# A change to a kernel

A Trainium2 kernel in raw Bass. Each change is traced through the code before it is run; then its result is given, and at the end why.

## The inputs

The reference program's inputs, by name, type and shape:

~~~text
r_input_ids: int32 [2048, 50]
r_input_mask: int32 [2048, 50]
L0_rec_emb_table: float32 [12501, 128]
L0_rec_gru_kernel: float32 [128, 384]
L0_rec_gru_rec_kernel: float32 [128, 384]
L0_rec_gru_bias: float32 [2, 384]
~~~

## The kernel

This version passes the check below.

~~~python
from contextlib import ExitStack
from dataclasses import dataclass
import concourse.bass as bass
from concourse import mybir
F32 = mybir.dt.float32
F32R = mybir.dt.float32r
I32 = mybir.dt.int32
U32 = mybir.dt.uint32
ALU = mybir.AluOpType
ACT = mybir.ActivationFunctionType
AX = mybir.AxisListType
P = 128
LANE = 512
HALF = LANE // 2
LANES = 4
CHUNK = 512
BANK = 512
BIG = 1.0e30
HUGE = 3.0e38
COPIES = 128
@dataclass
class Block:
    lane: int
    c0: int
    width: int
    t: int
    prev: int
    slots: list
    uses: list
    freed: int
    split: bool = False
    parts: int = 0
    vocab: int = -1
    front: range = range(0)
    behind: range = range(0)
    early: bool = False
@dataclass
class Pair:
    tile: int
    v0: int
    width: int
    parts: int
def schedule(T):
    a, b = [(lane, 0, HALF) for lane in range(LANES)], [(lane, HALF, HALF) for lane in range(LANES)]
    order = [a[0], a[1], b[0], b[1]] * T
    second = len(order)
    order += [a[2], b[2], a[3], a[2], b[2], b[3]] * (T // 2)
    third = len(order)
    order += [a[3], b[3]] * (T - T // 2)
    def units(g):
        if g < second:
            return 0, 0, False
        return 1, int(g >= third or (g - second) % 3 == 2), False
    return order, second, units, [range(0, 4), range(4, 6), range(6, 8)]
def plan(T, chunks):
    order, split_from, units, groups = schedule(T)
    RING = 8
    taken = [0] * (2 * LANES)
    latest = [-1] * (2 * LANES)
    filled, user = [0] * RING, [-1] * RING
    blocks, place = [], 0
    for g, (lane, c0, width) in enumerate(order):
        halves = range(2 * lane + c0 // HALF, 2 * lane + (c0 + width) // HALF)
        t = taken[halves[0]]
        assert all(taken[h] == t for h in halves)
        slots = [(place + i) % RING for i in range(len(halves))]
        place += len(halves)
        freed = max(user[s] for s in slots)
        for s in slots:
            filled[s] += 1
            user[s] = g
        blocks.append(Block(lane, c0, width, t, max(latest[h] for h in halves), slots, [filled[s] for s in slots], freed))
        blocks[g].split = g >= split_from and t > 0
        for h in halves:
            taken[h] += 1
            latest[h] = g
    assert all(n == T for n in taken)
    follower, parts = [None] * (2 * LANES), 0
    wanted = [False] * len(blocks)
    for g in reversed(range(len(blocks))):
        b = blocks[g]
        for h in range(2 * b.lane + b.c0 // HALF, 2 * b.lane + (b.c0 + b.width) // HALF):
            if follower[h] is None or blocks[follower[h]].split:
                wanted[g] = True
            follower[h] = g
    for g, b in enumerate(blocks):
        if wanted[g]:
            parts += 1
            b.parts = parts
    for i in range(len(chunks)):
        blocks[4 * i].vocab = i
    unit = 0
    for g, b in enumerate(blocks):
        front, behind, b.early = units(g)
        b.front, b.behind = range(unit, unit + front), range(unit + front, unit + front + behind)
        unit += front + behind
    assert unit % 2 == 0
    pairs = []
    for group in groups:
        for i, (v0, width) in enumerate(chunks):
            for h in group:
                parts = blocks[latest[h]].parts if i == 0 else 0
                for b in blocks:
                    if 2 * len(pairs) in (*b.front, *b.behind):
                        assert blocks.index(b) > max(latest[h], 4 * len(chunks) - 4)
                pairs.append(Pair(2 * h, v0, width, parts))
    assert len(pairs) == 2 * LANES * len(chunks)
    return blocks, pairs, unit // 2
def gru_logits(nc, ids, mask, emb, w_in, w_rec, bias, out):
    B, T = ids.shape
    V, H = emb.shape
    G = 3 * H
    NT = B // P
    TPL = LANE // P
    SETS = 2
    FULL = V // CHUNK
    REST = V - FULL * CHUNK
    TPC = CHUNK // P
    VP = V + V % 2
    SLOTS = 4
    STORES = 4
    PUTS = 4
    UPP = 2
    WHOLE = [(j, P) for j in range(TPC)]
    RAGGED = [(j, min(P, REST - j * P)) for j in range((REST + P - 1) // P)]
    CHUNKS = [(FULL * CHUNK, REST)] + [(c * CHUNK, CHUNK) for c in range(FULL)]
    FREEZE = V + COPIES
    assert H == P and B == LANES * LANE and len(RAGGED) == 2
    blocks, pairs, BESIDE = plan(T, CHUNKS)
    table = nc.dram_tensor("gate_table", [FREEZE + 1, G], F32).ap()
    out_v = out.rearrange("(p n) v -> p n v", n=NT)
    with ExitStack() as ctx:
        def sb(name, shape, dt=F32):
            return ctx.enter_context(nc.sbuf_tensor(name, shape, dt))
        def psum(name, shape):
            return ctx.enter_context(nc.psum_tensor(name, shape, F32))
        def sem(name):
            return ctx.enter_context(nc.semaphore(name))
        ident = sb("ident", [P, P], F32R)
        w_in_sb = sb("w_in_sb", [P, G])
        w_in_hi = sb("w_in_hi", [P, G], F32R)
        w_in_lo = sb("w_in_lo", [P, G], F32R)
        w_rec_sb = sb("w_rec_sb", [P, G])
        w_rec_hi = sb("w_rec_hi", [P, G], F32R)
        w_rec_lo = sb("w_rec_lo", [P, G], F32R)
        bias_sb = sb("bias_sb", [P, 2, 3])
        zr_bias = sb("zr_bias", [P, 2])
        warm = sb("warm", [P, SETS])
        nan_row = sb("nan_row", [P, NT])
        index = sb("index", [P, NT, T], U32)
        gathered = sb("gathered", [P, STORES, TPC, G], F32R)
        state = sb("state", [P, LANES, LANE])
        state_hi = sb("state_hi", [P, LANES, LANE], F32R)
        state_lo = sb("state_lo", [P, LANES, LANE], F32R)
        table_rows = sb("table_rows", [P, STORES, TPC, G])
        emb_rows = sb("emb_rows", [P, SLOTS, TPC, H])
        embT_hi = sb("embT_hi", [P, VP], F32R)
        embT_lo = sb("embT_lo", [P, VP], F32R)
        logits = sb("logits", [P, PUTS * UPP, CHUNK])
        length = sb("length", [P, NT])
        last = sb("last", [P, NT])
        wrap = sb("wrap", [P, NT])
        bad = sb("bad", [P, NT])
        copy_int = sb("copy_int", [P, 1], I32)
        copy_f = sb("copy_f", [P, 1])
        steps_sb = table_rows[:].rearrange("p k n g -> p (k n g)")[:, 0:3 * SETS * LANE].rearrange("p (a b c) -> p a b c", a=3, b=SETS)
        r_sb, cand, kept = steps_sb[:, 0], steps_sb[:, 1], steps_sb[:, 2]
        rowsT_hi = state_hi[:, 2:4]
        rowsT_lo = state_lo[:, 2:4]
        freeze_row = state[0:1, 2, 0:G]
        scratch = logits[:].rearrange("p n v -> p (n v)")
        ids_sb = scratch[:, 0:NT * T].bitcast(I32)
        mask_sb = scratch[:, NT * T:2 * NT * T].bitcast(I32)
        row_f = scratch[:, 2 * NT * T:3 * NT * T]
        flag_f = scratch[:, 3 * NT * T:4 * NT * T]
        t_int = scratch[:, 4 * NT * T:(4 * NT + 1) * T].bitcast(I32)
        t_f32 = scratch[:, (4 * NT + 1) * T:(4 * NT + 2) * T]
        z_ps = psum("z_ps", [P, SETS, BANK])
        r_ps = psum("r_ps", [P, SETS, BANK])
        c_ps = psum("c_ps", [P, SETS, BANK])
        x_ps = psum("x_ps", [P, 2, CHUNK])
        s_ids = sem("s_ids")
        s_w_in = sem("s_w_in")
        s_small = sem("s_small")
        s_zeroed = sem("s_zeroed")
        s_ident = sem("s_ident")
        s_iota = sem("s_iota")
        s_bias = sem("s_bias")
        s_w_in_parts = sem("s_w_in_parts")
        s_w_rec_parts = sem("s_w_rec_parts")
        s_math = sem("s_math")
        s_freeze_row = sem("s_freeze_row")
        s_freeze_out = sem("s_freeze_out")
        s_copies = sem("s_copies")
        s_emb = [sem(f"s_emb{s}") for s in range(SLOTS)]
        s_rowsT_ps = sem("s_rowsT_ps")
        s_rowsT_hi = sem("s_rowsT_hi")
        s_rowsT_lo = sem("s_rowsT_lo")
        s_proj = sem("s_proj")
        s_proj_dve = sem("s_proj_dve")
        s_proj_act = sem("s_proj_act")
        s_table = [sem(f"s_table{k}") for k in range(STORES)]
        s_gather = [sem(f"s_gather{s}") for s in range(2 * STORES)]
        s_turned = sem("s_turned")
        s_rec = sem("s_rec")
        s_z_in = sem("s_z_in")
        s_r = sem("s_r")
        s_z = sem("s_z")
        s_scaled = sem("s_scaled")
        s_cand = sem("s_cand")
        s_kept = sem("s_kept")
        s_new = sem("s_new")
        s_start = sem("s_start")
        s_state = sem("s_state")
        s_state_hi = sem("s_state_hi")
        s_state_lo = sem("s_state_lo")
        s_rows = sem("s_rows")
        s_rowsT = sem("s_rowsT")
        s_hi = sem("s_hi")
        s_lo = sem("s_lo")
        s_unit = sem("s_unit")
        s_copied = [sem(f"s_copied{j}") for j in range(UPP)]
        s_out = [sem(f"s_out{p}") for p in range(PUTS)]
        def tiles_at(i):
            return RAGGED if i == 0 else WHOLE
        def width_at(i):
            return CHUNKS[i][1]
        def rows_at(rows, i):
            return rows[bass.ds(CHUNKS[i][0], CHUNK), :].rearrange("(p n) h -> p n h", n=TPC)
        def ragged_rows(j, m):
            return slice(FULL * CHUNK + j * P, FULL * CHUNK + j * P + m)
        def tiles_made(i):
            before = 0 if i == 0 else len(RAGGED) + TPC * (i - 1)
            return before, before // 2
        def stores_of(k, i):
            return len(range(k, i, STORES)) + (len(RAGGED) - 1 if k == 0 and i > 0 else 0)
        def tile_rows(slot, n):
            return gathered[:, slot // 2, 2 * (slot % 2) + n]
        def tiles_of(b):
            first = b.lane * TPL + b.c0 // P
            return [(n, b.slots[n // 2], n % 2, first + n) for n in range(b.width // P)]
        def chunk_rows(i):
            return emb[bass.ds(CHUNKS[i][0], CHUNK), :].rearrange("(n p) h -> p n h", p=P)
        block = ctx.enter_context(nc.Block())
        @block.sync
        def _(sp):
            sp.dma_start(w_in_sb[:], w_in).then_inc(s_w_in, 16)
            def load_rows(i):
                s = i % SLOTS
                if i == 0:
                    for j, m in RAGGED:
                        sp.dma_start(emb_rows[0:m, 0, j, :], emb[ragged_rows(j, m), :]).then_inc(s_emb[0], 16)
                else:
                    sp.dma_start(emb_rows[:, s], rows_at(emb, i)).then_inc(s_emb[s], 16)
            def store_rows(i):
                k = i % STORES
                sp.wait_ge(s_proj_dve, tiles_made(i + 1)[1])
                sp.wait_ge(s_proj_act, tiles_made(i + 1)[1])
                if i > 0:
                    sp.dma_start(rows_at(table, i), table_rows[:, k]).then_inc(s_table[k], 16)
                    return
                for j, m in RAGGED:
                    sp.dma_start(table[ragged_rows(j, m), :], table_rows[0:m, 0, j, :]).then_inc(s_table[0], 16)
                j, m = RAGGED[-1]
                last_row = table_rows[m - 1:m, 0, j, :].rearrange("p (a g) -> p a g", a=1)
                sp.dma_start(table[V:V + COPIES, :].rearrange("(a n) g -> a n g", a=1),
                             last_row.to_broadcast([1, COPIES, G])).then_inc(s_copies, 16)
            for i in range(SLOTS):
                load_rows(i)
            sp.dma_start(ids_sb, ids.rearrange("(p n) t -> p (n t)", n=NT)).then_inc(s_ids, 16)
            sp.dma_start(mask_sb, mask.rearrange("(p n) t -> p (n t)", n=NT)).then_inc(s_ids, 16)
            sp.dma_start(w_rec_sb[:], w_rec).then_inc(s_small, 16)
            with nc.allow_non_contiguous_dma(reason="768 words of bias, once"):
                for k in range(2):
                    sp.dma_start(bias_sb[:, k, :], bias[k].rearrange("(g p) -> p g", p=P)).then_inc(s_small, 16)
            sp.wait_ge(s_freeze_row, 2)
            sp.dma_start(table[FREEZE:FREEZE + 1, :], freeze_row).then_inc(s_freeze_out, 16)
            for i in range(len(CHUNKS)):
                if i + SLOTS < len(CHUNKS):
                    sp.wait_ge(s_rowsT_ps, i + 1)
                    load_rows(i + SLOTS)
                store_rows(i)
            sp.wait_ge(s_rowsT_ps, len(CHUNKS))
            for j, m in RAGGED:
                sp.dma_start(emb_rows[0:m, 0, j, :], emb[ragged_rows(j, m), :]).then_inc(s_rows, 16)
            for i in range(1, len(CHUNKS)):
                sp.wait_ge(s_rowsT, i)
                sp.dma_start(emb_rows[:, 0], chunk_rows(i)).then_inc(s_rows, 16)
            for u, pair in enumerate(pairs):
                p = u % PUTS
                for j in range(UPP):
                    sp.wait_ge(s_copied[j], u + 1)
                sp.dma_start(out_v[:, pair.tile:pair.tile + UPP, bass.ds(pair.v0, pair.width)],
                             logits[:, p * UPP:(p + 1) * UPP, 0:pair.width]).then_inc(s_out[p], 16)
            for p in range(PUTS):
                sp.wait_ge(s_out[p], 16 * len(range(p, len(pairs), PUTS)))
        @block.gpsimd
        def _(pool):
            nc.gpsimd.memset(ident[:].bitcast(F32), 0.0).then_inc(s_zeroed, 1)
            nc.gpsimd.iota(t_int, pattern=[[1, T]], base=0, channel_multiplier=0).then_inc(s_iota, 1)
            nc.gpsimd.iota(copy_int[:], pattern=[[0, 1]], base=1, channel_multiplier=1).then_inc(s_iota, 1)
            pool.wait_ge(s_zeroed, 1)
            nc.gpsimd.affine_select(out=ident[:], in_=ident[:].bitcast(F32), compare_op=ALU.not_equal, fill=1.0, base=0,
                                    pattern=[[-1, P]], channel_multiplier=1).then_inc(s_ident, 1)
            if VP > V:
                nc.gpsimd.memset(embT_hi[:, V:VP].bitcast(F32), 0.0)
                nc.gpsimd.memset(embT_lo[:, V:VP].bitcast(F32), 0.0)
            for lane in range(2):
                nc.gpsimd.memset(state[:, lane], 0.0).then_inc(s_start, 1)
            for k in range(STORES):
                pool.wait_ge(s_table[k], 16 * stores_of(k, len(CHUNKS)))
            pool.wait_ge(s_freeze_out, 16)
            pool.wait_ge(s_copies, 16)
            pool.wait_ge(s_math, MATH_STEPS)
            for b in blocks:
                if b.freed >= 0:
                    pool.wait_ge(s_turned, b.freed + 1)
                for _, slot, n, tile in tiles_of(b):
                    nc.gpsimd.indirect_dma_start(
                        tile_rows(slot, n).bitcast(F32), None, table,
                        bass.IndirectOffsetOnAxis(ap=index[:, tile, b.t:b.t + 1], axis=0)).then_inc(s_gather[slot], 16)
        @block.tensor
        def _(pe):
            pe.wait_ge(s_ident, 1)
            def turn_rows(bank, slot, tiles):
                for j, m in tiles:
                    turned = nc.tensor.transpose(x_ps[:, bank, j * P:j * P + m], emb_rows[0:m, slot, j, :],
                                                 ident[0:m, 0:m].bitcast(F32))
                return turned
            def transpose_rows(i):
                pe.wait_ge(s_emb[i % SLOTS], 16 * (len(range(i % SLOTS, i + 1, SLOTS)) + (i % SLOTS == 0) * (len(RAGGED) - 1)))
                if i >= 2:
                    pe.wait_ge(s_rowsT_lo, i - 1)
                turn_rows(i % 2, i % SLOTS, tiles_at(i)).then_inc(s_rowsT_ps, 1)
            def project(i):
                pe.wait_ge(s_rowsT_lo, i + 1)
                for j, m in tiles_at(i):
                    if i > 0 and j < len(tiles_at(i - 1)):
                        pe.wait_ge((s_proj_dve, s_proj_act)[j % 2], tiles_made(i - 1)[1] + j // 2 + 1)
                    bank = (z_ps, r_ps)[j // 2][0:m, j % 2, 0:G]
                    high = rowsT_hi[:, i % 2, j * P:j * P + m]
                    low = rowsT_lo[:, i % 2, j * P:j * P + m]
                    nc.tensor.matmul(bank, high, w_in_hi[:], start=True, stop=False)
                    nc.tensor.matmul(bank, high, w_in_lo[:], start=False, stop=False)
                    nc.tensor.matmul(bank, low, w_in_hi[:], start=False, stop=True).then_inc(s_proj, 1)
            transpose_rows(0)
            transpose_rows(1)
            pe.wait_ge(s_w_in_parts, 2)
            for i in range(len(CHUNKS)):
                project(i)
                if i + 2 < len(CHUNKS):
                    transpose_rows(i + 2)
            pe.wait_ge(s_small, 16 * 3)
            pe.wait_ge(s_w_rec_parts, 2)
            pe.wait_ge(s_proj_dve, tiles_made(len(CHUNKS))[1])
            pe.wait_ge(s_proj_act, tiles_made(len(CHUNKS))[1])
            def add_rows(bank, b, gate, first):
                for n, slot, k, _ in tiles_of(b):
                    turned = nc.tensor.matmul(bank[:, n * P:(n + 1) * P].bitcast(F32R),
                                              tile_rows(slot, k)[:, gate * H:(gate + 1) * H],
                                              ident[:], is_transpose=True, start=(first and n == 0), stop=True,
                                              skip_group_check=True)
                return turned
            def add_state(bank, h, gate, first):
                return nc.tensor.matmul(bank, w_rec_sb[:, gate * H:(gate + 1) * H], h, start=first, stop=True,
                                        skip_group_check=True)
            def add_high(bank, high, gate, first):
                cols = slice(gate * H, (gate + 1) * H)
                nc.tensor.matmul(bank, w_rec_hi[:, cols], high, start=first, stop=True, skip_group_check=True)
                return nc.tensor.matmul(bank, w_rec_lo[:, cols], high, start=False, stop=True, skip_group_check=True)
            def add_low(bank, low, gate):
                return nc.tensor.matmul(bank, w_rec_hi[:, gate * H:(gate + 1) * H], low, start=False, stop=True,
                                        skip_group_check=True)
            def vocabulary(i):
                pe.wait_ge(s_rows, 16 * (len(RAGGED) + i))
                if i > 0:
                    pe.wait_ge(s_lo, i)
                turn_rows(0, 0, tiles_at(i)).then_inc(s_rowsT, 1)
            def unit(pair, j, bank):
                even = pair.width + pair.width % 2
                lane, n = (pair.tile + j) // TPL, (pair.tile + j) % TPL
                high = state_hi[:, lane, n * P:(n + 1) * P]
                low = state_lo[:, lane, n * P:(n + 1) * P]
                nc.tensor.matmul(bank[:, 0:even], high, embT_hi[:, bass.ds(pair.v0, even)], start=True, stop=False)
                nc.tensor.matmul(bank[:, 0:even], high, embT_lo[:, bass.ds(pair.v0, even)], start=False, stop=False)
                nc.tensor.matmul(bank[:, 0:even], low, embT_hi[:, bass.ds(pair.v0, even)],
                                 start=False, stop=True).then_inc(s_unit, 1)
            def unit_beside(w):
                u, j = w // UPP, w % UPP
                pair = pairs[u]
                if u == 0:
                    pe.wait_ge(s_lo, len(CHUNKS))
                else:
                    pe.wait_ge(s_copied[j], u)
                if pair.parts and j == 0:
                    pe.wait_ge(s_state_lo, pair.parts)
                unit(pair, j, x_ps[:, j])
            def step(g, b):
                h, high, low = (s[:, b.lane, b.c0:b.c0 + b.width] for s in (state, state_hi, state_lo))
                z_bank, r_bank, c_bank = (t[:, g % SETS, 0:b.width] for t in (z_ps, r_ps, c_ps))
                for slot, use in zip(b.slots, b.uses):
                    pe.wait_ge(s_gather[slot], 16 * 2 * use)
                pe.wait_ge(s_z, g + 1)
                add_rows(r_bank, b, 1, True)
                if b.t == 0:
                    pe.wait_ge(s_start, 2 if b.lane < 2 else 4)
                if g >= SETS:
                    pe.wait_ge(s_state, max(b.prev, g - SETS) + 1)
                if not b.split:
                    add_state(r_bank, h, 1, False).then_inc(s_rec, 1)
                    add_state(c_bank, h, 2, True).then_inc(s_rec, 1)
                    add_rows(z_bank, b, 0, True)
                    add_state(z_bank, h, 0, False).then_inc(s_z_in, 1)
                else:
                    pe.wait_ge(s_state_hi, blocks[b.prev].parts)
                    add_high(r_bank, high, 1, False)
                    add_high(c_bank, high, 2, True)
                    pe.wait_ge(s_state_lo, blocks[b.prev].parts)
                    add_low(r_bank, low, 1).then_inc(s_rec, 1)
                    add_low(c_bank, low, 2).then_inc(s_rec, 1)
                    add_rows(z_bank, b, 0, True)
                    add_high(z_bank, high, 0, False)
                    add_low(z_bank, low, 0).then_inc(s_z_in, 1)
                if b.vocab >= 0:
                    vocabulary(b.vocab)
                for w in b.front:
                    unit_beside(w)
                pe.wait_ge(s_scaled, g + 1)
                add_rows(c_bank, b, 2, False).then_inc(s_turned, 1)
                for w in b.behind:
                    unit_beside(w)
            for g, b in enumerate(blocks):
                step(g, b)
            for u in range(BESIDE, len(pairs)):
                i, pair = u - BESIDE, pairs[u]
                for j in range(UPP):
                    if i != 1:
                        pe.wait_ge(s_copied[j], u if i == 0 else u - 1)
                    if i == 1 and j == 0:
                        pe.wait_ge(s_state, len(blocks))
                    if pair.parts and j == 0:
                        pe.wait_ge(s_state_lo, pair.parts)
                    unit(pair, j, (x_ps, z_ps)[i % 2][:, j])
        @block.scalar
        def _(act):
            def table_high(i):
                act.wait_ge(s_rowsT_ps, i + 1)
                if i >= 2:
                    act.wait_ge(s_proj, tiles_made(i - 1)[0])
                nc.scalar.copy(rowsT_hi[:, i % 2, 0:width_at(i)], x_ps[:, i % 2, 0:width_at(i)]).then_inc(s_rowsT_hi, 1)
            def table_tiles(i):
                for j, m in tiles_at(i)[1::2]:
                    act.wait_ge(s_proj, tiles_made(i)[0] + j + 1)
                    if i >= STORES and j == 1:
                        act.wait_ge(s_table[i % STORES], 16 * stores_of(i % STORES, i))
                        if i == STORES:
                            act.wait_ge(s_copies, 16)
                    nc.scalar.copy(table_rows[0:m, i % STORES, j, :], (z_ps, r_ps)[j // 2][0:m, 1, 0:G]).then_inc(s_proj_act, 1)
            table_high(0)
            for i in range(len(CHUNKS)):
                if i + 1 < len(CHUNKS):
                    table_high(i + 1)
                table_tiles(i)
            act.wait_ge(s_bias, 1)
            for b in range(SETS):
                nc.scalar.activation(warm[:, b:b + 1], zr_bias[:, b:b + 1], ACT.Sigmoid).then_inc(s_z, 1)
            def high_part(i):
                v0, width = CHUNKS[i]
                act.wait_ge(s_rowsT, i + 1)
                nc.scalar.copy(embT_hi[:, bass.ds(v0, width)], x_ps[:, 0, 0:width]).then_inc(s_hi, 1)
            def copy_unit(u, j, bank):
                pair, p = pairs[u], u % PUTS
                act.wait_ge(s_unit, UPP * u + j + 1)
                if u >= PUTS:
                    act.wait_ge(s_out[p], 16 * (u // PUTS))
                nc.scalar.activation(logits[:, p * UPP + j, 0:pair.width], bank[:, 0:pair.width], ACT.Identity,
                                     bias=nan_row[:, pair.tile + j:pair.tile + j + 1]).then_inc(s_copied[j], 1)
            def gate(g, b):
                r, new = r_sb[:, g % SETS, 0:b.width], cand[:, g % SETS, 0:b.width]
                r_bank, z_bank, c_bank = (t[:, g % SETS, 0:b.width] for t in (r_ps, z_ps, c_ps))
                act.wait_ge(s_rec, 2 * g + 1)
                nc.scalar.activation(r, r_bank, ACT.Sigmoid, bias=zr_bias[:, 1:2]).then_inc(s_r, 1)
                act.wait_ge(s_z_in, g + 1)
                nc.scalar.activation(z_bank, z_bank, ACT.Sigmoid, bias=zr_bias[:, 0:1]).then_inc(s_z, 1)
                if b.vocab >= 0:
                    high_part(b.vocab)
                if b.early:
                    for w in b.front:
                        copy_unit(w // UPP, w % UPP, x_ps[:, w % UPP])
                act.wait_ge(s_turned, g + 1)
                nc.scalar.activation(new, c_bank, ACT.Tanh, bias=bias_sb[:, 0, 2:3]).then_inc(s_cand, 1)
                for w in (*(() if b.early else b.front), *b.behind):
                    copy_unit(w // UPP, w % UPP, x_ps[:, w % UPP])
            for g, b in enumerate(blocks):
                gate(g, b)
            for u in range(BESIDE, len(pairs)):
                copy_unit(u, 0, (x_ps, z_ps)[(u - BESIDE) % 2][:, 0])
        @block.vector
        def _(dve):
            nc.vector.memset(freeze_row[:, 0:H], BIG).then_inc(s_freeze_row, 1)
            nc.vector.memset(freeze_row[:, H:G], 0.0).then_inc(s_freeze_row, 1)
            def split(high, low, whole, s_parts):
                nc.vector.tensor_copy(high, whole).then_inc(s_parts, 1)
                dve.wait_ge(s_parts, 1)
                nc.vector.tensor_tensor(low, whole, high.bitcast(F32), ALU.subtract).then_inc(s_parts, 1)
            dve.wait_ge(s_w_in, 16)
            split(w_in_hi[:], w_in_lo[:], w_in_sb[:], s_w_in_parts)
            def table_low(i):
                dve.wait_ge(s_rowsT_hi, i + 1)
                k, width = i % 2, width_at(i)
                nc.vector.tensor_tensor(rowsT_lo[:, k, 0:width], x_ps[:, k, 0:width], rowsT_hi[:, k, 0:width].bitcast(F32),
                                        ALU.subtract).then_inc(s_rowsT_lo, 1)
            def table_tiles(i):
                for j, m in tiles_at(i)[0::2]:
                    dve.wait_ge(s_proj, tiles_made(i)[0] + j + 1)
                    if i >= STORES and j == 0:
                        dve.wait_ge(s_table[i % STORES], 16 * stores_of(i % STORES, i))
                        if i == STORES:
                            dve.wait_ge(s_copies, 16)
                    nc.vector.tensor_copy(table_rows[0:m, i % STORES, j, :], (z_ps, r_ps)[j // 2][0:m, 0, 0:G]).then_inc(s_proj_dve, 1)
            def weights():
                dve.wait_ge(s_small, 16 * 3)
                nc.vector.tensor_tensor(zr_bias[:], bias_sb[:, 0, 0:2], bias_sb[:, 1, 0:2], ALU.add).then_inc(s_bias, 1)
                split(w_rec_hi[:], w_rec_lo[:], w_rec_sb[:], s_w_rec_parts)
            steps = [0]
            def chained(ins):
                steps[0] += 1
                ins.then_inc(s_math, 1)
                dve.wait_ge(s_math, steps[0])
            def last_positions():
                dve.wait_ge(s_ids, 32)
                dve.wait_ge(s_iota, 2)
                chained(nc.vector.tensor_copy(copy_f[:], copy_int[:]))
                chained(nc.vector.tensor_reduce(length[:], mask_sb.rearrange("p (n t) -> p n t", t=T), AX.X, ALU.add))
                chained(nc.vector.tensor_scalar(length[:], length[:], -1.0, None, ALU.add))
                chained(nc.vector.tensor_scalar(wrap[:], length[:], 0.0, float(T), ALU.is_lt, ALU.mult))
                chained(nc.vector.tensor_tensor(last[:], length[:], wrap[:], ALU.add))
            def nan_rows():
                chained(nc.vector.tensor_scalar(bad[:], last[:], 0.0, None, ALU.is_lt))
                chained(nc.vector.tensor_scalar(wrap[:], last[:], float(T - 1), None, ALU.is_gt))
                chained(nc.vector.tensor_tensor(bad[:], bad[:], wrap[:], ALU.add))
                chained(nc.vector.tensor_scalar(bad[:], bad[:], HUGE, HUGE, ALU.mult, ALU.mult))
                chained(nc.vector.tensor_tensor(nan_row[:], bad[:], bad[:], ALU.subtract))
            def token_rows():
                chained(nc.vector.tensor_copy(row_f, ids_sb))
                chained(nc.vector.tensor_scalar(flag_f, row_f, 0.0, float(V), ALU.is_lt, ALU.mult))
                chained(nc.vector.tensor_tensor(row_f, row_f, flag_f, ALU.add))
                chained(nc.vector.tensor_scalar(flag_f, row_f, float(V - 1), copy_f[:, 0:1], ALU.is_gt, ALU.mult))
                chained(nc.vector.tensor_scalar(row_f, row_f, 0.0, float(V - 1), ALU.max, ALU.min))
                chained(nc.vector.tensor_tensor(row_f, row_f, flag_f, ALU.add))
            def behind_last():
                chained(nc.vector.tensor_copy(t_f32, t_int))
                chained(nc.vector.tensor_tensor(flag_f.rearrange("p (n t) -> p n t", t=T),
                                        t_f32.rearrange("p (a t) -> p a t", a=1).to_broadcast([P, NT, T]),
                                        last[:].rearrange("p (n a) -> p n a", a=1).to_broadcast([P, NT, T]), ALU.is_gt))
                chained(nc.vector.scalar_tensor_tensor(out=index[:].rearrange("p n t -> p (n t)"), in0=flag_f,
                                                       scalar=float(FREEZE), in1=row_f, op0=ALU.mult, op1=ALU.max))
            between = {1: weights, 2: last_positions, 3: nan_rows, 5: token_rows, 7: behind_last}
            table_low(0)
            for i in range(len(CHUNKS)):
                if i + 1 < len(CHUNKS):
                    table_low(i + 1)
                table_tiles(i)
                if i in between:
                    between[i]()
            assert steps[0] == MATH_STEPS
            def state_parts(g, b):
                h, high, low = (s[:, b.lane, b.c0:b.c0 + b.width] for s in (state, state_hi, state_lo))
                dve.wait_ge(s_state, g + 1)
                nc.vector.tensor_copy(high, h).then_inc(s_state_hi, 1)
                dve.wait_ge(s_state_hi, b.parts)
                nc.vector.tensor_tensor(low, h, high.bitcast(F32), ALU.subtract).then_inc(s_state_lo, 1)
            def low_part(i):
                v0, width = CHUNKS[i]
                dve.wait_ge(s_hi, i + 1)
                nc.vector.tensor_tensor(embT_lo[:, bass.ds(v0, width)], x_ps[:, 0, 0:width],
                                        embT_hi[:, bass.ds(v0, width)].bitcast(F32), ALU.subtract).then_inc(s_lo, 1)
            def update(g, b):
                h = state[:, b.lane, b.c0:b.c0 + b.width]
                z, r, new, kept_b, c_bank = (t[:, g % SETS, 0:b.width] for t in (z_ps, r_sb, cand, kept, c_ps))
                dve.wait_ge(s_rec, 2 * g + 2)
                dve.wait_ge(s_r, g + 1)
                nc.vector.scalar_tensor_tensor(out=c_bank, in0=c_bank, scalar=bias_sb[:, 1, 2:3], in1=r,
                                               op0=ALU.add, op1=ALU.mult).then_inc(s_scaled, 1)
                if g > 0 and blocks[g - 1].parts:
                    state_parts(g - 1, blocks[g - 1])
                dve.wait_ge(s_z, g + 1 + SETS)
                nc.vector.tensor_tensor(kept_b, z, h, ALU.mult).then_inc(s_kept, 1)
                if b.vocab >= 0:
                    low_part(b.vocab)
                dve.wait_ge(s_cand, g + 1)
                nc.vector.scalar_tensor_tensor(out=c_bank, in0=z, scalar=-1.0, in1=new, op0=ALU.add, op1=ALU.mult).then_inc(s_new, 1)
                dve.wait_ge(s_kept, g + 1)
                dve.wait_ge(s_new, g + 1)
                nc.vector.tensor_tensor(h, kept_b, c_bank, ALU.subtract).then_inc(s_state, 1)
            for g, b in enumerate(blocks):
                update(g, b)
                if g == 3:
                    for lane in range(2, 4):
                        nc.vector.memset(state[:, lane], 0.0).then_inc(s_start, 1)
            state_parts(len(blocks) - 1, blocks[-1])
            for u in range(BESIDE, len(pairs)):
                pair, p = pairs[u], u % PUTS
                dve.wait_ge(s_unit, UPP * u + 2)
                if u >= PUTS:
                    dve.wait_ge(s_out[p], 16 * (u // PUTS))
                nc.vector.tensor_scalar(logits[:, p * UPP + 1, 0:pair.width], (x_ps, z_ps)[(u - BESIDE) % 2][:, 1, 0:pair.width],
                                        nan_row[:, pair.tile + 1:pair.tile + 2], None, ALU.add).then_inc(s_copied[1], 1)
MATH_STEPS = 5 + 5 + 6 + 3
_INS = ['r_input_ids', 'r_input_mask', 'L0_rec_emb_table', 'L0_rec_gru_kernel', 'L0_rec_gru_rec_kernel',
        'L0_rec_gru_bias']
def kernel(**inputs):
    import numpy as _np
    import concourse.bacc as _bacc
    from concourse import mybir as _mybir
    from concourse.bass_utils import run_bass_kernel_spmd as _run
    nc = _bacc.Bacc("TRN2", target_bir_lowering=False, num_devices=1)
    arrays, args = {}, []
    for name in _INS:
        a = _np.ascontiguousarray(inputs[name])
        arrays[f"in_{name}_dram"] = a
        args.append(nc.dram_tensor(f"in_{name}_dram", a.shape, _mybir.dt.from_np(a.dtype), kind="ExternalInput").ap())
    shape = (inputs['r_input_ids'].shape[0], inputs['L0_rec_emb_table'].shape[0])
    args.append(nc.dram_tensor("out_0_dram", shape, F32, kind="ExternalOutput").ap())
    gru_logits(nc, *args)
    r = _run(nc, [arrays], core_ids=[0])
    return r.results[0]["out_0_dram"]
~~~

## The check

Each version is built for the chip and then run in the instruction-level simulator with its race detector on. The run must end, and the outputs must be finite and agree with the reference within bounds. A version can fail by a data race, a semaphore race, a deadlock, NaN or inf, wrong values, a read of memory that it has not written, or a refusal by the build. The simulator fills memory that was never written with NaN and refuses most reads of bytes that still belong to an earlier tile.

## Change 1, to the kernel above

~~~diff
--- before.py
+++ after.py
@@ -33,7 +33,7 @@
     vocab: int = -1
     front: range = range(0)
     behind: range = range(0)
-    early: bool = False
+    skewed: bool = False
 @dataclass
 class Pair:
     tile: int
@@ -49,11 +49,11 @@
     order += [a[3], b[3]] * (T - T // 2)
     def units(g):
         if g < second:
-            return 0, 0, False
-        return 1, int(g >= third or (g - second) % 3 == 2), False
-    return order, second, units, [range(0, 4), range(4, 6), range(6, 8)]
+            return 0, 0
+        return 1, int(g >= third or (g - second) % 3 == 2)
+    return order, second, third, units, [range(0, 4), range(4, 6), range(6, 8)]
 def plan(T, chunks):
-    order, split_from, units, groups = schedule(T)
+    order, split_from, skewed, units, groups = schedule(T)
     RING = 8
     taken = [0] * (2 * LANES)
     latest = [-1] * (2 * LANES)
@@ -91,7 +91,8 @@
         blocks[4 * i].vocab = i
     unit = 0
     for g, b in enumerate(blocks):
-        front, behind, b.early = units(g)
+        b.skewed = g < skewed
+        front, behind = units(g)
         b.front, b.behind = range(unit, unit + front), range(unit + front, unit + front + behind)
         unit += front + behind
     assert unit % 2 == 0
@@ -113,6 +114,7 @@
     NT = B // P
     TPL = LANE // P
     SETS = 2
+    CSETS = 3
     FULL = V // CHUNK
     REST = V - FULL * CHUNK
     TPC = CHUNK // P
@@ -176,8 +178,8 @@
         t_int = scratch[:, 4 * NT * T:(4 * NT + 1) * T].bitcast(I32)
         t_f32 = scratch[:, (4 * NT + 1) * T:(4 * NT + 2) * T]
         z_ps = psum("z_ps", [P, SETS, BANK])
-        r_ps = psum("r_ps", [P, SETS, BANK])
-        c_ps = psum("c_ps", [P, SETS, BANK])
+        r_ps = psum("r_ps", [P, BANK])
+        c_ps = psum("c_ps", [P, CSETS, BANK])
         x_ps = psum("x_ps", [P, 2, CHUNK])
         s_ids = sem("s_ids")
         s_w_in = sem("s_w_in")
@@ -221,6 +223,7 @@
         s_unit = sem("s_unit")
         s_copied = [sem(f"s_copied{j}") for j in range(UPP)]
         s_out = [sem(f"s_out{p}") for p in range(PUTS)]
+        table_banks = (z_ps[:, 0], z_ps[:, 1], r_ps[:], c_ps[:, 0])
         def tiles_at(i):
             return RAGGED if i == 0 else WHOLE
         def width_at(i):
@@ -337,7 +340,7 @@
                 for j, m in tiles_at(i):
                     if i > 0 and j < len(tiles_at(i - 1)):
                         pe.wait_ge((s_proj_dve, s_proj_act)[j % 2], tiles_made(i - 1)[1] + j // 2 + 1)
-                    bank = (z_ps, r_ps)[j // 2][0:m, j % 2, 0:G]
+                    bank = table_banks[j][0:m, 0:G]
                     high = rowsT_hi[:, i % 2, j * P:j * P + m]
                     low = rowsT_lo[:, i % 2, j * P:j * P + m]
                     nc.tensor.matmul(bank, high, w_in_hi[:], start=True, stop=False)
@@ -395,22 +398,23 @@
                 if pair.parts and j == 0:
                     pe.wait_ge(s_state_lo, pair.parts)
                 unit(pair, j, x_ps[:, j])
-            def step(g, b):
-                h, high, low = (s[:, b.lane, b.c0:b.c0 + b.width] for s in (state, state_hi, state_lo))
-                z_bank, r_bank, c_bank = (t[:, g % SETS, 0:b.width] for t in (z_ps, r_ps, c_ps))
+            def parts_of(b):
+                return (s[:, b.lane, b.c0:b.c0 + b.width] for s in (state, state_hi, state_lo))
+            def products(g, b):
+                h, high, low = parts_of(b)
+                r_bank, c_bank = r_ps[:, 0:b.width], c_ps[:, g % CSETS, 0:b.width]
                 for slot, use in zip(b.slots, b.uses):
                     pe.wait_ge(s_gather[slot], 16 * 2 * use)
-                pe.wait_ge(s_z, g + 1)
+                if g > 0:
+                    pe.wait_ge(s_r, g)
                 add_rows(r_bank, b, 1, True)
                 if b.t == 0:
                     pe.wait_ge(s_start, 2 if b.lane < 2 else 4)
-                if g >= SETS:
-                    pe.wait_ge(s_state, max(b.prev, g - SETS) + 1)
+                if g >= CSETS:
+                    pe.wait_ge(s_state, max(b.prev, g - CSETS) + 1)
                 if not b.split:
                     add_state(r_bank, h, 1, False).then_inc(s_rec, 1)
                     add_state(c_bank, h, 2, True).then_inc(s_rec, 1)
-                    add_rows(z_bank, b, 0, True)
-                    add_state(z_bank, h, 0, False).then_inc(s_z_in, 1)
                 else:
                     pe.wait_ge(s_state_hi, blocks[b.prev].parts)
                     add_high(r_bank, high, 1, False)
@@ -418,19 +422,37 @@
                     pe.wait_ge(s_state_lo, blocks[b.prev].parts)
                     add_low(r_bank, low, 1).then_inc(s_rec, 1)
                     add_low(c_bank, low, 2).then_inc(s_rec, 1)
-                    add_rows(z_bank, b, 0, True)
+            def update_gate(g, b):
+                h, high, low = parts_of(b)
+                z_bank = z_ps[:, g % SETS, 0:b.width]
+                if g >= SETS:
+                    pe.wait_ge(s_new, g - SETS + 1)
+                add_rows(z_bank, b, 0, True)
+                if not b.split:
+                    add_state(z_bank, h, 0, False).then_inc(s_z_in, 1)
+                else:
                     add_high(z_bank, high, 0, False)
                     add_low(z_bank, low, 0).then_inc(s_z_in, 1)
+            def beside(b):
                 if b.vocab >= 0:
                     vocabulary(b.vocab)
                 for w in b.front:
                     unit_beside(w)
+            def candidate_rows(g, b):
                 pe.wait_ge(s_scaled, g + 1)
-                add_rows(c_bank, b, 2, False).then_inc(s_turned, 1)
+                add_rows(c_ps[:, g % CSETS, 0:b.width], b, 2, False).then_inc(s_turned, 1)
                 for w in b.behind:
                     unit_beside(w)
             for g, b in enumerate(blocks):
-                step(g, b)
+                products(g, b)
+                if b.skewed:
+                    beside(b)
+                if g > 0 and blocks[g - 1].skewed:
+                    candidate_rows(g - 1, blocks[g - 1])
+                update_gate(g, b)
+                if not b.skewed:
+                    beside(b)
+                    candidate_rows(g, b)
             for u in range(BESIDE, len(pairs)):
                 i, pair = u - BESIDE, pairs[u]
                 for j in range(UPP):
@@ -455,7 +477,7 @@
                         act.wait_ge(s_table[i % STORES], 16 * stores_of(i % STORES, i))
                         if i == STORES:
                             act.wait_ge(s_copies, 16)
-                    nc.scalar.copy(table_rows[0:m, i % STORES, j, :], (z_ps, r_ps)[j // 2][0:m, 1, 0:G]).then_inc(s_proj_act, 1)
+                    nc.scalar.copy(table_rows[0:m, i % STORES, j, :], table_banks[j][0:m, 0:G]).then_inc(s_proj_act, 1)
             table_high(0)
             for i in range(len(CHUNKS)):
                 if i + 1 < len(CHUNKS):
@@ -475,24 +497,27 @@
                     act.wait_ge(s_out[p], 16 * (u // PUTS))
                 nc.scalar.activation(logits[:, p * UPP + j, 0:pair.width], bank[:, 0:pair.width], ACT.Identity,
                                      bias=nan_row[:, pair.tile + j:pair.tile + j + 1]).then_inc(s_copied[j], 1)
-            def gate(g, b):
-                r, new = r_sb[:, g % SETS, 0:b.width], cand[:, g % SETS, 0:b.width]
-                r_bank, z_bank, c_bank = (t[:, g % SETS, 0:b.width] for t in (r_ps, z_ps, c_ps))
+            def reset_gate(g, b):
                 act.wait_ge(s_rec, 2 * g + 1)
-                nc.scalar.activation(r, r_bank, ACT.Sigmoid, bias=zr_bias[:, 1:2]).then_inc(s_r, 1)
+                nc.scalar.activation(r_sb[:, g % SETS, 0:b.width], r_ps[:, 0:b.width], ACT.Sigmoid, bias=zr_bias[:, 1:2]).then_inc(s_r, 1)
+            def update_gate(g, b):
+                z_bank = z_ps[:, g % SETS, 0:b.width]
                 act.wait_ge(s_z_in, g + 1)
                 nc.scalar.activation(z_bank, z_bank, ACT.Sigmoid, bias=zr_bias[:, 0:1]).then_inc(s_z, 1)
                 if b.vocab >= 0:
                     high_part(b.vocab)
-                if b.early:
-                    for w in b.front:
-                        copy_unit(w // UPP, w % UPP, x_ps[:, w % UPP])
+            def candidate(g, b):
                 act.wait_ge(s_turned, g + 1)
-                nc.scalar.activation(new, c_bank, ACT.Tanh, bias=bias_sb[:, 0, 2:3]).then_inc(s_cand, 1)
-                for w in (*(() if b.early else b.front), *b.behind):
+                nc.scalar.activation(cand[:, g % SETS, 0:b.width], c_ps[:, g % CSETS, 0:b.width], ACT.Tanh, bias=bias_sb[:, 0, 2:3]).then_inc(s_cand, 1)
+            for g, b in enumerate(blocks):
+                reset_gate(g, b)
+                if g > 0 and blocks[g - 1].skewed:
+                    candidate(g - 1, blocks[g - 1])
+                update_gate(g, b)
+                if not b.skewed:
+                    candidate(g, b)
+                for w in (*b.front, *b.behind):
                     copy_unit(w // UPP, w % UPP, x_ps[:, w % UPP])
-            for g, b in enumerate(blocks):
-                gate(g, b)
             for u in range(BESIDE, len(pairs)):
                 copy_unit(u, 0, (x_ps, z_ps)[(u - BESIDE) % 2][:, 0])
         @block.vector
@@ -517,7 +542,7 @@
                         dve.wait_ge(s_table[i % STORES], 16 * stores_of(i % STORES, i))
                         if i == STORES:
                             dve.wait_ge(s_copies, 16)
-                    nc.vector.tensor_copy(table_rows[0:m, i % STORES, j, :], (z_ps, r_ps)[j // 2][0:m, 0, 0:G]).then_inc(s_proj_dve, 1)
+                    nc.vector.tensor_copy(table_rows[0:m, i % STORES, j, :], table_banks[j][0:m, 0:G]).then_inc(s_proj_dve, 1)
             def weights():
                 dve.wait_ge(s_small, 16 * 3)
                 nc.vector.tensor_tensor(zr_bias[:], bias_sb[:, 0, 0:2], bias_sb[:, 1, 0:2], ALU.add).then_inc(s_bias, 1)
@@ -575,26 +600,38 @@
                 dve.wait_ge(s_hi, i + 1)
                 nc.vector.tensor_tensor(embT_lo[:, bass.ds(v0, width)], x_ps[:, 0, 0:width],
                                         embT_hi[:, bass.ds(v0, width)].bitcast(F32), ALU.subtract).then_inc(s_lo, 1)
-            def update(g, b):
-                h = state[:, b.lane, b.c0:b.c0 + b.width]
-                z, r, new, kept_b, c_bank = (t[:, g % SETS, 0:b.width] for t in (z_ps, r_sb, cand, kept, c_ps))
+            def scaled(g, b):
+                c_bank = c_ps[:, g % CSETS, 0:b.width]
                 dve.wait_ge(s_rec, 2 * g + 2)
                 dve.wait_ge(s_r, g + 1)
-                nc.vector.scalar_tensor_tensor(out=c_bank, in0=c_bank, scalar=bias_sb[:, 1, 2:3], in1=r,
+                nc.vector.scalar_tensor_tensor(out=c_bank, in0=c_bank, scalar=bias_sb[:, 1, 2:3], in1=r_sb[:, g % SETS, 0:b.width],
                                                op0=ALU.add, op1=ALU.mult).then_inc(s_scaled, 1)
-                if g > 0 and blocks[g - 1].parts:
-                    state_parts(g - 1, blocks[g - 1])
+            def keep(g, b):
                 dve.wait_ge(s_z, g + 1 + SETS)
-                nc.vector.tensor_tensor(kept_b, z, h, ALU.mult).then_inc(s_kept, 1)
-                if b.vocab >= 0:
-                    low_part(b.vocab)
+                nc.vector.tensor_tensor(kept[:, g % SETS, 0:b.width], z_ps[:, g % SETS, 0:b.width],
+                                        state[:, b.lane, b.c0:b.c0 + b.width], ALU.mult).then_inc(s_kept, 1)
+            def new_state(g, b):
+                h = state[:, b.lane, b.c0:b.c0 + b.width]
+                z, new, kept_b, c_bank = z_ps[:, g % SETS, 0:b.width], cand[:, g % SETS, 0:b.width], kept[:, g % SETS, 0:b.width], c_ps[:, g % CSETS, 0:b.width]
                 dve.wait_ge(s_cand, g + 1)
                 nc.vector.scalar_tensor_tensor(out=c_bank, in0=z, scalar=-1.0, in1=new, op0=ALU.add, op1=ALU.mult).then_inc(s_new, 1)
                 dve.wait_ge(s_kept, g + 1)
                 dve.wait_ge(s_new, g + 1)
                 nc.vector.tensor_tensor(h, kept_b, c_bank, ALU.subtract).then_inc(s_state, 1)
             for g, b in enumerate(blocks):
-                update(g, b)
+                before = blocks[g - 1] if g > 0 else None
+                if before and before.skewed:
+                    keep(g - 1, before)
+                scaled(g, b)
+                if before and before.skewed:
+                    new_state(g - 1, before)
+                if before and before.parts:
+                    state_parts(g - 1, before)
+                if b.vocab >= 0:
+                    low_part(b.vocab)
+                if not b.skewed:
+                    keep(g, b)
+                    new_state(g, b)
                 if g == 3:
                     for lane in range(2, 4):
                         nc.vector.memset(state[:, lane], 0.0).then_inc(s_start, 1)
~~~

### Trace

1. Hunks in order.
- `early` becomes `skewed`. `units` returns two values and `schedule` also returns `third`. `plan` sets `b.skewed = g < skewed`.
- `CSETS = 3`. `r_ps` shrinks to one bank and `c_ps` grows to three.
- `table_banks` maps table tile j to z0, z1, r, c0, for PE, ACT and DVE.
- PE `step` splits into `products`, `update_gate`, `beside` and `candidate_rows`. Waits on `s_z` and on `s_state` at `g - SETS` are replaced by `s_r`, `s_new` and `s_state` at `g - CSETS`.
- ACT `gate` splits into `reset_gate`, `update_gate`, `candidate`. The copies come at the end of each trip.
- DVE `update` splits into `scaled`, `keep`, `new_state`, with `state_parts` and `low_part` moved.

2. PSUM space: z 2, r 1, c 3, x 2 gives 8 banks of 2 KiB, exactly the eight that the Trainium skill's PSUM page gives per partition. It fits.

3. Table phase: is each bank's reader still the one PE waits for? Tile j=3 sits in c0 and ACT reads it (`[1::2]`). Tile j=2 sits in r and DVE reads it (`[0::2]`). PE waits `(s_proj_dve, s_proj_act)[j % 2]`, which matches. Before the main loop PE waits for both full counts, so the banks are drained. G is 384, inside 512.

4. `r_ps` in one bank: `products(g)` writes with `first_mm` after `pe.wait_ge(s_r, g)`. That count means sigmoid g-1 has completed its read. At g=0 step 3 covers it. Closed.

5. `c_ps[g % 3]`: its last user is g-3, whose final read is the subtract that increments `s_state` to g-2. PE waits `s_state >= max(b.prev, g - 3) + 1`, at least g-2. For g=0..2 the banks are fresh, or c0 drained by step 3. The interleaved groups for g-1 and g lie in different banks, so `first_mm` of one does not clear the other's written-bits.

6. `z_ps[g % 2]`: rewritten after `s_new >= g-1`, the new-candidate op of g-2. That op reads z last; `keep(g-2)` precedes it on DVE, a strict FIFO queue. The ACT sigmoid of g-2 came before through `s_z`. Closed.

7. `r_sb`, `cand`, `kept`, two sets each. ACT trip g writes `r_sb[g%2]` after `s_rec >= 2g+1`; PE passed `s_scaled >= g-1` in `candidate_rows(g-2)` on trip g-1, so `scaled(g-2)` has finished reading. `candidate(g)` waits `s_turned >= g+1`, behind `scaled(g)`, which DVE issues after its own wait `s_new >= g-1`; the read of `cand` by g-2 is over. `kept[g%2]` is read by subtract g-2 and rewritten by `keep(g)` two DVE trips later. Between them DVE waits `s_new >= g` for a later op on the same FIFO engine. No fault is shown there.

8. State dependence: in the middle phase the order is a2 b2 a3 a2 b2 b3, so `prev` is at most g-3. `new_state(g-3)` is issued on DVE trip g-2, ahead of `scaled(g)`; `state_parts(g-3)` is issued there too. At the switch, block `third` is a3 with `prev = third-4`, and b3 has `prev = third-1`, updated on trip `third`. No cycle appears. Vocabulary: `low_part` on trip g waits for `high_part`, which follows `s_z_in` of g, which needs only `s_new` of g-2. No cycle.

9. Output units beside the recurrence. `units` gives front 1 for every block from `second`, and behind 1 when `g >= third or (g - second) % 3 == 2`. With k = g - second, the numbers are:
- k=0: front 0
- k=1: front 1
- k=2: front 2, behind 3
- k=3: front 4
- k=4: front 5

In PE's skewed trip, `beside(b)` runs before `candidate_rows(g - 1, blocks[g - 1])`, and `for w in b.behind: unit_beside(w)` lives in `candidate_rows`. Does the unit order stay 0, 1, 2, 3, 4? Trip k=2 issues unit 2. Trip k=3 issues unit 4 in `beside`, then unit 3 in `candidate_rows(k=2)`. The order on PE is 0, 1, 2, 4, 3.

10. Does anything depend on that order? ACT `copy_unit` waits `act.wait_ge(s_unit, UPP * u + j + 1)`, which is w+1, a count that identifies a unit only if PE issues in number order. Run it:
- ACT trip k=2 reaches `(*b.front, *b.behind)` = 2, 3. Copy 2 waits `s_unit >= 3`, met by units 0, 1, 2. It raises `s_copied[0]` to 2.
- Unit 4 has u=2, j=0, and PE waits `s_copied[0] >= 2`. It is met; unit 4 writes `x_ps[:, 0]` and raises `s_unit` to 4.
- Copy 3 has u=1, j=1 and waits `s_unit >= 4`. Unit 4 meets it, not unit 3.
- Unit 3's own wait is `s_copied[1] >= 1`, met by copy 1, and in PE order it also stands behind `s_scaled` of k=2. It then writes `x_ps[:, 1]`.

So the ACT read of `x_ps[:, 1]` for copy 3 and PE's matmuls of unit 3 into the same bank have no order between them. The PSUM page describes a TensorE write against a ScalarE read of one bank and quadrant as a collision. Copy 3 could also take what unit 1 left there, or a partial sum.

11. Could another wait delay copy 3 until unit 3 is done? The `s_turned` wait of `candidate(k=2)` stands in ACT trip k=3, after copy 3. `s_out` is skipped because u=1 is below `PUTS`. Nothing closes it. Could unit 3 be held behind copy 3? Neither its own wait nor the waits ahead of it on PE name `s_copied[1] >= 2`.

12. Is this stretch reached? `third` is `second + 6 * (T // 2)`. The `vocab` blocks sit at `4 * i` in the first `4T` blocks, and `between` has key 7 with the assertion on `steps`, so there are at least 8 chunks. The low parts must finish before the first units, which wait `s_lo >= len(CHUNKS)`, so T is at least 8 in a run that ends. Trip k=3 therefore exists and is skewed; the swap recurs every third block.

13. Does it hang instead? PE unit 4 needs copy 2, which ACT gives before copy 3; copy 3 needs `s_unit >= 4`, which unit 4 gives. Both proceed, so no deadlock arises. `s_unit` has increments from PE alone, in a fixed order, so the wait is satisfied by a determined but wrong increment.

14. Weighing: buffers, bank rotation and state chain hold. The unit swap leaves the ACT read and the PE write of `x_ps[:, 1]` unordered on every schedule, first at k=3. Wrong logits for that tile could follow, but the race detector meets the unordered pair first. The forecast is a data race.

Verdict before the run: it fails with a data race (chance of passing: 3 in 100).

### Result

The version failed with a data race.

~~~text
PsumBankConflict: PSUM bank conflict (core 0): Activation READ(x_ps) and the earlier PE WRITE(x_ps) both use PSUM bank 7, partitions 0-31, and nothing orders them: the earlier instruction is PE instruction #2340 and engine Activation is only synchronized with PE instructions through #2335.
Prior Instruction I-7243 :  PE Matmult out=[dt.float32@x_ps_set+512:[[1024, 128], [1, 214]]] in=[dt.float32r@embT_hi_set+12288:[[12502, 128], [1, 214]], dt.float32r@state_lo_set+384:[[2048, 128], [1, 128]]] start_tensor_calc=False stop_tensor_calc=True tile_size=(128, 128) tile_position=(0, 0)  update:S[s_unit]++1
Current Instruction I-14613 : ACT Activation wait:S[s_unit]>=4 out=[dt.float32@logits_set+1536:[[4096, 128], [1, 213]]] in=[dt.float32@x_ps_set+512:[[1024, 128], [1, 213]], dt.float32@nan_row_set+3:[[16, 128], [1, 1]], 1, 0] func=ActivationFunctionType.Identity  update:S[s_copied1]++1
~~~

## Trying a fix

Step 10 found this: Activation's copy 3, waiting `s_unit` >= 4, reads `x_ps` bank 7 unordered with PE #2340, synchronized only through #2335. Unit 4 supplies the fourth increment. Issuing `b.behind` directly after `b.front` in `beside` restores number order and keeps the skew.

~~~diff
--- before.py
+++ after.py
@@ -437,11 +437,9 @@
                 if b.vocab >= 0:
                     vocabulary(b.vocab)
-                for w in b.front:
+                for w in (*b.front, *b.behind):
                     unit_beside(w)
             def candidate_rows(g, b):
                 pe.wait_ge(s_scaled, g + 1)
                 add_rows(c_ps[:, g % CSETS, 0:b.width], b, 2, False).then_inc(s_turned, 1)
-                for w in b.behind:
-                    unit_beside(w)
             for g, b in enumerate(blocks):
                 products(g, b)
~~~

PE now issues each trip's units together, so every `s_unit` count names its unit. A trip's units w and w+1 need copies w-2 and w-1, both issued on earlier ACT trips, so the earlier placement closes no cycle. The first `s_state_lo` waits concern blocks whose candidates are already turned. PSUM stays at eight banks. The remaining risk is a hidden fault in the rotations or at the switch to unskewed blocks; a pass is more likely. Chance of passing: 88 in 100.

The patched version passed the check.

The pass confirms that the reordered PE units remove the conflict and that no further fault shows in the check; it was not run on a chip. The patch cures the fault. It gives up the place of every `b.behind` unit after `candidate_rows`, in unskewed blocks too, where the order was already right. Calling `candidate_rows(g - 1, blocks[g - 1])` before `beside(b)` in the skewed loop would also restore number order.

## Why change 1 failed

The code sets the rule: a bare count on `s_unit` names a unit only while PE issues units in numeric order. Before the change `step` gave that order, issuing one block's front and behind units before the next block's. On a chip (not run), copy 3 may read unit 1's old result, and an overlap is the `PSUM_COLLISION` of the Trainium skill's PSUM page: real harm.

The trace in hindsight. The forecast was right, and steps 9 and 10 decided it. One clause of step 8 is too narrow: `s_z_in` of g needs more than `s_new` of g-2, since PE issues `update_gate(g)` after `products(g)`, with its waits, and in the skewed loop after `candidate_rows(g - 1, blocks[g - 1])`, which waits `s_scaled` >= g. DVE issues that `scaled(g-1)` one trip earlier, so the finding of no cycle stands. Step 7's distance of two DVE trips between subtract g-2 and `keep(g)` is one trip at the switch, for g = `third` and g = `third` + 1. The wait for `s_new` >= g still stands between the two there, so its finding holds.

Step 11's finding that no other wait holds copy 3 back is borne out by the message's last synchronized PE instruction. Step 2's eight banks fit, since the build went through. The patched version leaves the buffer rotation of steps 4 to 7 unchanged, and it ran clean. Step 13's absence of a hang in the failing version was not run past the conflict.

To carry over. When a loop is software-pipelined so that part of one trip's work moves into the next, recompute the order in which one engine issues numbered work items, and check every wait that takes a bare semaphore count for the completion of a particular item.
